# A change to a kernel

A Trainium2 kernel in raw Bass. Each change is traced through the code before it is run; then its result is given, and at the end why.

## The inputs

From the reference program:

~~~python
kernel_name = 'mk_conv_attn_hybrid_d4_conv_nchw512_r4_16571d'
~~~

The reference program's inputs, by name, type and shape:

~~~text
x: float32 [16, 128, 16, 16]
L0_conv_memory: float32 [256, 128]
L1_conv_w1: float32 [384, 128]
L1_conv_b1: float32 [384]
L1_conv_wa: float32 [128, 128]
L1_conv_ba: float32 [128]
L1_conv_wb: float32 [384, 128]
L1_conv_bb: float32 [384]
L1_conv_w2: float32 [128, 128]
L1_conv_b2: float32 [128]
L2_attn_wq: float32 [128, 128]
L2_attn_wk: float32 [128, 128]
L2_attn_wv: float32 [128, 128]
L2_attn_wo: float32 [128, 16]
L2_ffn_gate_w: float32 [16, 128]
L2_ffn_wg: float32 [16, 512, 128]
L2_ffn_wu: float32 [16, 512, 128]
L2_ffn_wd: float32 [16, 128, 512]
L2_ffn_swg: float32 [256, 128]
L2_ffn_swu: float32 [256, 128]
L2_ffn_swd: float32 [128, 256]
L3_attn_w_qkv: float32 [384, 128]
L3_attn_w_out: float32 [128, 128]
L3_ffn_W_router: float32 [128, 8]
L3_ffn_W1: float32 [8, 128, 512]
L3_ffn_b1: float32 [8, 512]
L3_ffn_W2: float32 [8, 512, 128]
L3_ffn_b2: float32 [8, 128]
~~~

## The kernel

This version passes the check below. Parts that the changes do not touch are left out, as marked.

~~~python
from contextlib import ExitStack
import concourse.bass as bass
from concourse import mybir
import numpy as np
F32 = mybir.dt.float32
BF16 = mybir.dt.bfloat16
I32 = mybir.dt.int32
U32 = mybir.dt.uint32
ALU = mybir.AluOpType
ACT = mybir.ActivationFunctionType
AX = mybir.AxisListType
P = 128
C = 128
B, HH, WW = 16, 16, 16
T = HH * WW
NT = B * T // P
MEM = 256
NH, HD = 8, 16
BH = B * NH
# ... lines 20 to 24 left out
    def sb(self, name, shape, dt=F32):
        return self.ctx.enter_context(self.nc.sbuf_tensor(name, shape, dt))
    def ps(self, name, shape, dt=F32):
        return self.ctx.enter_context(self.nc.psum_tensor(name, shape, dt))
    def sem(self, name):
        self.sems.append(self.nc.alloc_semaphore(name))
        return self.sems[-1]
# ... lines 32 to 35 left out
def in_turn(eng, n, depth, body):
    for j in range(min(depth, n)):
        body(j, j, True)
    if n > depth:
        assert n % depth == 0
# ... lines 41 to 46 stand in the diff
        mem_rows = s.sb("mem_rows", [P, 2, C])
        mem_sq = s.sb("mem_sq", [P, 2, C])
# ... lines 49 to 116 left out
        self.mv = s.sb(name + "_mv", [P, B, 2])
        self.both = s.sb(name + "_both", [P, 2, B])
# ... lines 119 to 125 left out
        self.summed = s.sem(name + "_summed")
        self.step = s.sem(name + "_step")
        self.rstd = s.sem(name + "_rstd")
def norm_vector(dve, g, keep, eps=1e-5):
# ... lines 130 to 178 left out
        added = s.sem("l0_added")
# ... lines 180 to 183 left out
            def image(b, u, early):
                if not early:
                    act.wait_ge(similar, b - 1)
                act.activation(xn[:, u].rearrange("p a b -> p (a b)"), keep.xc[:, b, :], ACT.Identity,
                               bias=keep.shift[:, bass.ds(b, 1)], scale=keep.rstd[:, bass.ds(b, 1)]).then_inc(normed, 1)
                act.wait_ge(normed, b + 1)
                act.activation(sq[:, u], xn[:, u], ACT.Square).then_inc(squared, 1)
                if not early:
                    act.wait_ge(looked, 6 * (b - 1))
                act.wait_ge(similar, b + 1)
                act.activation(length[:, u, :], ps_len[u][:, 0:2], ACT.Sqrt).then_inc(len_ready, 1)
# ... lines 195 to 198 left out
            def turn(b, u):
                pe.wait_ge(masked, 2 * (b + 1))
                for h in range(2):
                    last = pe.transpose(ps_row[u][:, h * P:(h + 1) * P], rowm[:, u, h, :], keep.ident[:])
                last.then_inc(turned, 1)
# ... lines 204 to 219 left out
            def image(b, u, early):
                pool.wait_ge(looked, 6 * b + 4)
                if not early:
                    pool.wait_ge(masked, 2 * (b - 1))
                pool.sem_inc(keep.waited)
                for h in range(2):
                    pool.indirect_dma_start(row[:, u, h, :], None, memory,
                                            bass.IndirectOffsetOnAxis(where[:, u, h, 0:1], 0)).then_inc(gathered[2 * u + h], 16)
# ... lines 228 to 268 left out
        self.bn, self.rstd, self.shift = keep.bn, keep.rstd2, keep.shift2
# ... lines 270 to 287 left out
        sums = s.sb("sums", [P, 5, B])
# ... lines 289 to 293 left out
        gate = s.sb("gate", [P, 3, B])
# ... lines 295 to 304 left out
        summed = s.sem("l1_summed")
# ... lines 306 to 410 left out
def shifted_convolution(nc, top, keep):
    with ExitStack() as ctx:
        s = Space(nc, ctx)
        w2g = s.sb("w2g", [P, 2, 3, C])
        both = s.sb("both", [P, 2, 5, C])
# ... lines 416 to 421 left out
        copied = s.sem("cv_copied")
        shifted = s.sem("cv_shifted")
# ... lines 424 to 429 stand in the diff
            def gate(b, u, early):
                if not early:
                    dve.wait_ge(joined, b - 1)
                for k in range(3):
                    dve.tensor_scalar(w2g[:, u, k, :], keep.w2t[:], keep.gate[:, k, bass.ds(b, 1)], None,
                                      ALU.mult).then_inc(gated, 1)
            def add(b, u, early):
                dve.wait_ge(shifted, b + 1)
                if not early:
# ... lines 439 to 469 stand in the diff
                pe.wait_ge(gated, 3 * b + 3)
                if not early:
                    pe.wait_ge(copied, 2 * (b - 1))
                for n in range(5):
                    last = pe.matmul(ps_both[u][:, n // 4, n % 4 * C:n % 4 * C + C], keep.w1s[:, n, :],
                                     w2g[:, u, GATE_OF_SHIFT[n], :], start=True, stop=True)
                last.then_inc(joined, 1)
            def shift(b, u, early):
                pe.wait_ge(copied, 2 * b + 2)
                if not early:
                    pe.wait_ge(added, b - 1)
                for n, (di, dj) in enumerate(SHIFTS):
                    last = pe.matmul(ps_z[u][:, 0:T], both[:, u, n, :], keep.pad[:, b, di:di + HH, dj:dj + WW],
                                     start=(n == 0), stop=(n == 4))
                last.then_inc(shifted, 1)
            def turn(b, u, early):
                pe.wait_ge(added, b + 1)
                if not early:
                    pe.wait_ge(stored, b - 1)
# ... lines 489 to 532 stand in the diff
        step = s.sem(name + "_step")
# ... lines 534 to 536 left out
        def _(act):
            act.wait_ge(step, 1)
# ... lines 539 to 550 stand in the diff
            dve.wait_ge(step, 2)
            dve.scalar_tensor_tensor(keep.tshift[:], mv[:, :, 0], -1.0, keep.tscale[:], ALU.mult, ALU.mult).then_inc(step, 1)
def soft_projections(nc, top, wqkv, wo, q_dram, keep):
    NG = 3 * NH
    with ExitStack() as ctx:
# ... lines 556 to 566 left out
        inv = s.sb("r_inv", [P, 2, NG])
# ... lines 568 to 582 left out
        summed = s.sem("r_summed")
        inverted = s.sem("r_inverted")
# ... lines 585 to 616 left out
        def _(act):
            def norm(j, u, early):
                if not early:
                    act.wait_ge(turned, j - 1)
                act.activation(xn[:, u, :], keep.t[:, j, :], ACT.Identity, bias=keep.tshift[:, bass.ds(j, 1)],
                               scale=keep.tscale[:, bass.ds(j, 1)]).then_inc(normed, 1)
            def exp(j, u, early):
                act.wait_ge(centred, j + 1)
                act.activation(e[:, u], e[:, u], ACT.Exp, scale=10.0).then_inc(exped, 1)
            def unpack(j, u, early):
                act.wait_ge(soft_turned, j + 1)
                act.activation(q_t[:, bass.ds(j * P, P)], ps_t[u][:, 0:P], ACT.Copy).then_inc(unpacked, 1)
                act.activation(keep.k_t[:, bass.ds(j * P, P)], ps_t[u][:, P:2 * P], ACT.Copy).then_inc(unpacked, 1)
# ... lines 630 to 636 stand in the diff
                dve.wait_ge(turned, j + 1)
# ... lines 638 to 640 left out
            def centre(j, u, early):
                q = ps_q[u][:, 0:3 * C].rearrange("p (g d) -> p g d", d=HD)
# ... lines 643 to 647 left out
                dve.tensor_tensor(e[:, u], q, peak[:, u, :, None].to_broadcast([P, NG, HD]), ALU.subtract).then_inc(centred, 1)
            def soften(j, u, early):
                dve.wait_ge(exped, j + 1)
                dve.tensor_reduce(total[:, u, :], e[:, u], AX.X, ALU.add).then_inc(summed, 1)
                dve.wait_ge(summed, j + 1)
                dve.reciprocal(inv[:, u, :], total[:, u, :]).then_inc(inverted, 1)
                dve.wait_ge(inverted, j + 1)
                if not early:
                    dve.wait_ge(soft_turned, j - 1)
                dve.tensor_tensor(soft[:, u], e[:, u], inv[:, u, :, None].to_broadcast([P, NG, HD]), ALU.mult).then_inc(softened, 1)
            def v_out(j, u, early):
# ... lines 659 to 665 stand in the diff
                pe.wait_ge(normed, j + 1)
                if not early:
                    pe.wait_ge(xt_ready, j - 1)
                pe.transpose(ps_x[u][:, 0:P], xn[:, u, :], keep.ident[:]).then_inc(turned, 1)
            def project(j, u, early):
# ... lines 671 to 674 left out
            def turn_soft(j, u, early):
# ... lines 676 to 678 left out
                for n in range(3):
                    last = pe.transpose(ps_t[u][:, n * P:(n + 1) * P], soft[:, u, n * NH:(n + 1) * NH, :], keep.ident[:])
                last.then_inc(soft_turned, 1)
            def mix(j, u, early):
                pe.wait_ge(unpacked, 3 * j + 3)
                if not early:
                    pe.wait_ge(v_ready, j - 1)
# ... lines 686 to 697 stand in the diff
        held = [s.sb(f"a_held{i}", [P, QUARTER, BH]) for i in range(4)]
        qx = s.sb("a_qx", [P, 2, QUARTER, NH])
        q_in = s.sb("a_q_in", [P, 4, QUARTER])
# ... lines 701 to 703 left out
        y = s.sb("a_y", [P, 2, T + 1])
# ... lines 705 to 712 stand in the diff
        ps_o = s.ps("a_ps_o", [P, 512])
# ... lines 714 to 717 left out
        scored = s.sem("a_scored")
        score_held = s.sem("a_score_held")
# ... lines 720 to 728 left out
        summed = s.sem("a_summed")
# ... lines 730 to 735 stand in the diff
        score_no = {}
        for q in range(4):
            for b in range(B):
                for k in range(chunks[q]):
                    score_no[q, b, k] = len(score_no)
        back_no = {}
        for g in range(NGROUP):
            for k in range(chunks[g // PER_Q]):
                back_no[g, k] = len(back_no)
        def before(no):
# ... lines 746 to 767 stand in the diff
                if g >= 2:
                    pe.wait_ge(scanned, GROUP * (g - 1))
                for i in range(GROUP):
                    for k in range(chunks[q]):
                        at = (i * chunks[q] + k) * P
                        last = pe.transpose(ps_row[g % 2][:, at // 512, at % 512:at % 512 + P],
                                            held[place[q][k]][:, GROUP * g % QUARTER + i, :], keep.ident[:])
                last.then_inc(row_turned, 1)
            def turn_back(g):
                q = g // PER_Q
                pe.wait_ge(exped, GROUP * (g + 1))
                for k in range(chunks[q]):
                    no = back_no[g, k]
                    if no >= 2:
                        a, d = before(no - 1)
                        if no % 2 == 0:
# ... lines 784 to 786 left out
                    for i in range(GROUP):
# ... lines 788 to 831 stand in the diff
                    no = back_no[g, k]
                    if no % 2 == 0:
                        act.wait_ge(back_turned, no + 1)
                        r = GROUP * g % QUARTER
                        act.activation(held[place[q][k]][:, r:r + GROUP, :].rearrange("p a b -> p (a b)"),
                                       ps_back[0][:], ACT.Copy).then_inc(back_act, 1)
            def exp(g):
                act.wait_ge(bias_ready, g + 1)
                for i in range(GROUP):
                    n = GROUP * g + i + 1
# ... lines 842 to 855 stand in the diff
            def scan(r):
                g, i = divmod(r, GROUP)
                nk = chunks[g // PER_Q]
# ... lines 859 to 866 left out
                at = i * nk * P
# ... lines 868 to 880 left out
            def back(g):
                q = g // PER_Q
                for k in range(chunks[q]):
                    no = back_no[g, k]
                    if no % 2 == 1:
                        dve.wait_ge(back_turned, no + 1)
# ... lines 887 to 903 stand in the diff
                    if g or i:
                        add_prior(GROUP * g + i - 1)
# ... lines 906 to 922 stand in the diff
                q, b = divmod(n, B)
                if n >= 4:
                    sp.wait_ge(qx_ready, n - 3)
                at = T * b + QUARTER * q
                sp.dma_start(q_in[:, n % 4, :], q_dram[:, at:at + QUARTER]).then_inc(q_loaded[n % 4], 16)
        @block.gpsimd
        def _(pool):
            def expand(q, b):
                n = B * q + b
                if n >= 2:
                    p, c = divmod(n - 2, B)
                    pool.wait_ge(scored, score_no[p, c, chunks[p] - 1] + 1)
                pool.wait_ge(q_loaded[n % 4], 16 * (n // 4 + 1))
                pool.tensor_tensor(qx[:, n % 2], q_in[:, n % 4, :, None].to_broadcast([P, QUARTER, NH]),
                                   keep.head8[:, None, :].to_broadcast([P, QUARTER, NH]), ALU.mult).then_inc(qx_ready, 1)
            def position(r):
# ... lines 939 to 951 stand in the diff
            pool.iota(iota_i[:], pattern=[[1, T]], base=0, channel_multiplier=0).then_inc(iota_ready, 1)
# ... lines 953 to 960 left out
            for g in range(NGROUP):
                if g + 1 < NGROUP:
                    for i in range(GROUP):
                        position(GROUP * (g + 1) + i)
                for q, b in scores_at(g):
# ... lines 966 to 977 stand in the diff
SLOTS = 80 * P
XR = 4
class Moe:
    def __init__(self, s, name, experts, swiglu):
        self.name, self.n, self.swiglu = name, experts, swiglu
        self.tiles = (B * T * TOPK // P + experts) // 2 * 2
        self.up = [s.sb(f"{name}_up{i}", [P, experts, HID]) for i in range(2 if swiglu else 1)]
        self.down = s.sb(f"{name}_down", [P, experts, KC, C])
# ... lines 986 to 988 left out
        self.slot = s.sb(f"{name}_slot", [P, NT, TOPK], U32)
# ... lines 990 to 993 left out
def load_experts(sp, m, up, down, b1=None, b2=None):
# ... lines 995 to 1003 left out
def route(nc, top, m, router, loads, xn, keep):
    E, N = m.n, NT * m.n
# ... lines 1006 to 1008 left out
        def sb(what, shape, dt=F32):
            return s.sb(f"{name}_{what}", shape, dt)
        def sem(what):
            return s.sem(f"{name}_{what}")
# ... lines 1013 to 1018 left out
        both = sb("both", [P, NT, E])
# ... lines 1020 to 1022 left out
        at = sb("at", [P, NT])
        inv = sb("inv", [P, NT])
# ... lines 1025 to 1030 left out
        before = sb("before", [P, P])
        count = sb("count", [P, E])
# ... lines 1033 to 1035 left out
        first = sb("first", [P, E])
# ... lines 1037 to 1044 left out
        step, exped, ranked = sem("step"), sem("exped"), sem("ranked")
# ... lines 1046 to 1073 left out
            def turn(j, u, early):
                pe.wait_ge(normed, 2 * j + 1)
                if not early:
                    pe.wait_ge(xt_ready, j - 1)
                pe.transpose(ps_x[u][:, 0:P], xs[:, u, :], keep.ident[:]).then_inc(turned, 1)
# ... lines 1079 to 1161 left out
def dispatch(nc, top, m, xs_dram, xn, shared, keep):
    with ExitStack() as ctx:
# ... lines 1164 to 1200 left out
        def _(act):
            def stage(j, u, early):
                if not early:
                    act.wait_ge(turned, j - 1)
                act.activation(xs[:, u, :], xn[:, j, :], ACT.Copy).then_inc(staged, 1)
            def silu(j, u, early):
# ... lines 1207 to 1210 left out
            def h_out(j, u, early):
                act.wait_ge(h_turned, j + 1)
# ... lines 1213 to 1219 stand in the diff
                dve.wait_ge(turned, j + 1)
                if not early:
                    dve.wait_ge(upped, j - 1)
                dve.tensor_copy(xt[:, u, :], ps_x[u][:, 0:P]).then_inc(xt_ready, 1)
            def multiply(j, u, early):
# ... lines 1225 to 1227 left out
                dve.tensor_tensor(hid[:, u, :], act_g[:, u, :], ps_u[u][:, H:2 * H], ALU.mult).then_inc(multiplied, 1)
            def add(j, u, early):
                dve.wait_ge(downed, j + 1)
                dve.tensor_tensor(keep.t[:, j, :], keep.t[:, j, :], ps_y[u][:, 0:C], ALU.add).then_inc(added, 1)
            lagged(dve, NT, 2, [(0, x_out), (1, multiply), (3, add)])
        @block.tensor
        def _(pe):
            def turn(j, u, early):
                pe.wait_ge(staged, j + 1)
                if not early:
                    pe.wait_ge(xt_ready, j - 1)
                pe.transpose(ps_x[u][:, 0:P], xs[:, u, :], keep.ident[:]).then_inc(turned, 1)
# ... lines 1240 to 1244 left out
            def turn_h(j, u, early):
# ... lines 1246 to 1251 left out
            def down_(j, u, early):
                pe.wait_ge(ht_ready, j + 1)
                if not early:
                    pe.wait_ge(added, j - 1)
                for k in range(HC):
# ... lines 1257 to 1263 stand in the diff
        s = Space(nc, ctx)
        xin = s.sb(f"{name}_xin", [P, XR, C])
# ... lines 1266 to 1269 left out
        yout = s.sb(f"{name}_yout", [P, XR, C])
# ... lines 1271 to 1276 left out
        stored = [s.sem(f"{name}_stored{i}") for i in range(XR)]
# ... lines 1278 to 1292 left out
            def store(j, u, early):
                pool.wait_ge(y_ready, j + 1)
                pool.dma_start(ys_dram[bass.ds(j * P, P), :], yout[:, u, :]).then_inc(stored[u], 16)
# ... lines 1296 to 1299 left out
        def _(pe):
            def turn(j, u, early):
                pe.wait_ge(loaded[u], 4 * (j - u) + 16)
                if not isinstance(j, int) or j:
                    pe.wait_ge(xt_ready, j)
                pe.transpose(ps_x[:, 0:P], xin[:, u, :], keep.ident[:]).then_inc(turned, 1)
# ... lines 1306 to 1313 left out
            def turn_h(j, u, early):
# ... lines 1315 to 1320 left out
            def down(j, u, early):
# ... lines 1322 to 1325 left out
                for k in range(KC):
                    last = pe.matmul(ps_y[:, 0:C], ht[:, u % 2, k, :], m.down[:, e, k, :], start=(k == 0), stop=(k == KC - 1))
                last.then_inc(downed, 1)
# ... lines 1329 to 1335 stand in the diff
                act.wait_ge(upped, j + 1)
                if not early:
                    act.wait_ge(hid_ready, j - 1)
                act.activation(act_g[:, u % 2, :], ps_g[u % 2][:], ACT.Silu).then_inc(silued, 1)
            def h_out(j, u, early):
                act.wait_ge(h_turned, j + 1)
                if not early:
# ... lines 1343 to 1349 stand in the diff
                dve.wait_ge(turned, j + 1)
                if not early:
                    dve.wait_ge(upped, j - 1)
                dve.tensor_copy(xt[:, u % 2, :], ps_x[:, 0:P]).then_inc(xt_ready, 1)
            def hidden(j, u, early):
                if not m.swiglu:
                    e = expert(dve, j)
                dve.wait_ge(silued if m.swiglu else upped, j + 1)
                if not early:
                    dve.wait_ge(h_turned, j - 1)
                if m.swiglu:
                    dve.tensor_tensor(hid[:, u % 2, :], act_g[:, u % 2, :], ps_u[u % 2][:], ALU.mult).then_inc(hid_ready, 1)
# ... lines 1362 to 1373 left out
            if not m.swiglu:
                dve.wait_ge(m.down_in, 16 * 4)
            lagged(dve, M, XR, [(0, x_out), (1, hidden), (3, y_out)])
def combine(nc, top, m, ys_dram, keep):
    name = m.name
    with ExitStack() as ctx:
        s = Space(nc, ctx)
# ... lines 1381 to 1386 stand in the diff
            for j in range(NT):
                if j >= 4:
                    pool.wait_ge(added, TOPK * (j - 3))
                for k in range(TOPK):
                    pool.indirect_dma_start(y[:, j % 4, k, :], None, ys_dram[0:m.tiles * P, :],
                                            bass.IndirectOffsetOnAxis(m.slot[:, j, k:k + 1], 0)).then_inc(fetched[j % 4][k], 16)
        @block.vector
        def _(dve):
            def tile(j, u, early):
                for k in range(TOPK):
                    dve.wait_ge(fetched[u][k], 4 * (j - u) + 16)
                    if k or not isinstance(j, int) or j:
# ... lines 1399 to 1404 stand in the diff
    most = max(lag + (UN - 1 if each else 0) for lag, each, _ in parts)
    span = 2 * UN
    first = -(-(most + span) // span) * span
    def step(base, u, static):
        for lag, each, body in parts:
            ahead, i = divmod(u - lag, UN)
            if not each and i:
                continue
            if static:
                if 0 <= ahead < B:
                    body(ahead, i, ahead % 2, ahead < 2)
            else:
                body(base + ahead, i, ahead % 2, False)
# ... lines 1418 to 1424 left out
def causal_attention(nc, top, wqk, wv, wout, keep):
    with ExitStack() as ctx:
# ... lines 1427 to 1441 left out
        inv = s.sb("c_inv", [P, 2, 2 * NH])
# ... lines 1443 to 1447 left out
        ps_o = s.ps("c_ps_o", [P, 512])
        ps_s = [s.ps(f"c_ps_s{i}", [P, 512]) for i in range(2)]
        ps_t = [s.ps(f"c_ps_t{i}", [P, 512]) for i in range(2)]
        (w_in, const, normed, turned, xt_ready, qk_done, v_done, qk_out, v_out, kx_ready, scored, peaked, centred,
         exped, e_turned, back_act, back_dve, weighed, inverted, o_ready, o_turned, ot_ready, y_done, added) = (
            s.sem("c_" + x) for x in ("w_in", "const", "normed", "turned", "xt_ready", "qk_done", "v_done", "qk_out",
# ... lines 1454 to 1459 stand in the diff
        def least(b, n):
# ... lines 1461 to 1503 left out
            def back(b, i, u, early):
                if i % 2 == 0:
                    act.wait_ge(e_turned, UN * b + i + 1)
                    if not early:
                        act.wait_ge(weighed, UN * b + i - 1)
                    elif UN * b + i >= 2:
                        act.wait_ge(weighed, UN * b + i - 1)
                    act.activation(pt[:, 0, :], ps_t[0][:], ACT.Copy).then_inc(back_act, 1)
# ... lines 1512 to 1518 left out
        def _(dve):
# ... lines 1520 to 1541 left out
            def back(b, i, u, early):
                if i % 2 == 1:
                    dve.wait_ge(e_turned, UN * b + i + 1)
                    if not early or UN * b + i >= 2:
                        dve.wait_ge(weighed, UN * b + i - 1)
                    dve.tensor_copy(pt[:, 1, :], ps_t[1][:]).then_inc(back_dve, 1)
            def o_norm(b, i, u, early):
                sums = ps_o[:, 0:2 * NH * (HD + 1)].rearrange("p (g d) -> p g d", d=HD + 1)
                dve.wait_ge(weighed, UN * b + UN)
                dve.reciprocal(inv[:, u, :], sums[:, :, HD]).then_inc(inverted, 1)
                dve.wait_ge(inverted, b + 1)
                if not early:
                    dve.wait_ge(o_turned, b - 1)
                dve.tensor_tensor(on[:, u], sums[:, :, 0:HD], inv[:, u, :, None].to_broadcast([P, 2 * NH, HD]), ALU.mult).then_inc(o_ready, 1)
            def add(b, i, u, early):
# ... lines 1557 to 1564 stand in the diff
            def turn_x(b, i, u, early):
# ... lines 1566 to 1574 left out
            def project(b, i, u, early):
# ... lines 1576 to 1587 left out
            def score(b, i, u, early):
                tile, h0, heads, keys = unit(i)
                n = UN * b + i
                if i == 0:
                    pe.wait_ge(kx_ready, b + 1)
                if not early or UN * b + i >= 2:
                    pe.wait_ge(centred, n - 1)
                pe.matmul(ps_s[i % 2][:], ident_b[:], mask[:, tile, :], start=True, stop=False)
                pe.matmul(ps_s[i % 2][:], q[:, u, tile * P:(tile + 1) * P], kx[:, u, h0:h0 + heads, 0:keys],
                          start=False, stop=True).then_inc(scored, 1)
# ... lines 1598 to 1639 left out
def hybrid(nc, a, out):
    q_dram = nc.dram_tensor("q_scratch", [P, B * T], F32, kind="Internal").ap()
    xs_dram = nc.dram_tensor("xs_scratch", [SLOTS, C], F32, kind="Internal").ap()
    ys_dram = nc.dram_tensor("ys_scratch", [SLOTS, C], F32, kind="Internal").ap()
    with ExitStack() as ctx:
        s = Space(nc, ctx)
        keep = Keep()
        keep.ident = s.sb("ident", [P, P])
# ... lines 1648 to 1653 stand in the diff
        with ExitStack() as conv:
# ... lines 1655 to 1657 left out
            keep.bn = s.sb("bn", [P, B, 6])
            keep.mem_t = s.sb("mem_t", [P, MEM])
            keep.rstd, keep.shift, keep.rstd2, keep.shift2 = (
# ... lines 1661 to 1674 left out
            keep.k_t = s.sb("k_t", [P, B * T])
            keep.vp = s.sb("vp", [P, NT, NH, HD + 1])
# ... lines 1677 to 1700 left out
        stored = s.sem("slots_stored")
        block = ctx.enter_context(nc.Block())
        rows = xs_dram.rearrange("(a p b) c -> a p (b c)", p=P, b=8)
# ... lines 1704 to 1715 left out
        image = s.sb("out_image", [P, 4, T])
# ... lines 1717 to 1719 left out
        stored = [s.sem(f"out_stored{i}") for i in range(4)]
# ... lines 1721 to 1731 left out
            def copy(b, u, early):
                dve.wait_ge(turned, b + 1)
                if not early:
                    dve.wait_ge(stored[u], 4 * (b - u))
                dve.tensor_copy(image[:, u, :], ps_t[u][:, 0:T]).then_inc(copied, 1)
# ... lines 1737 to 1739 left out
            def store(b, u, early):
                sp.wait_ge(copied, b + 1)
                sp.dma_start(out[b].rearrange("c h w -> c (h w)"), image[:, u, :]).then_inc(stored[u], 16)
# ... lines 1743 to 1780 left out
~~~

## The check

Each version is built for the chip and then run in the instruction-level simulator with its race detector on. The run must end, and the outputs must be finite and agree with the reference within bounds. A version can fail by a data race, a semaphore race, a deadlock, NaN or inf, wrong values, a read of memory that it has not written, or a refusal by the build. The simulator fills memory that was never written with NaN and refuses most reads of bytes that still belong to an earlier tile.

## Change 1, to the kernel above

~~~diff
--- before.py
+++ after.py
@@ -41,6 +41,21 @@
         with eng.Fori(1, n // depth) as i:
             for u in range(depth):
                 body(i * depth + u, u, False)
+def lagged(eng, n, depth, parts):
+    most = max(lag for lag, _ in parts)
+    first = -(-(most + depth) // depth) * depth
+    assert n % depth == 0 and n > first
+    def step(k, slot, early_steps):
+        for lag, body in parts:
+            if not early_steps or 0 <= k - lag < n:
+                body(k - lag, (slot - lag) % depth, early_steps and k - lag < depth)
+    for k in range(first):
+        step(k, k, True)
+    with eng.Fori(first // depth, n // depth) as i:
+        for u in range(depth):
+            step(i * depth + u, u, False)
+    for k in range(n, n + most):
+        step(k, k, True)
 def prepare_and_first_norm(nc, top, x, memory, keep):
     with ExitStack() as ctx:
         s = Space(nc, ctx)
@@ -424,6 +439,7 @@
         added = s.sem("cv_added")
         turned = s.sem("cv_turned")
         stored = s.sem("cv_stored")
+        counted = s.sem("cv_counted")
         block = ctx.enter_context(nc.Block())
         @block.vector
         def _(dve):
@@ -439,31 +455,24 @@
                     dve.wait_ge(turned, b - 1)
                 dve.scalar_tensor_tensor(xnew[:, u].rearrange("p a b -> p (a b)"), ps_z[u][:, 0:T],
                                          keep.zbias[:, bass.ds(b, 1)], keep.xc[:, b, :], ALU.add, ALU.add).then_inc(added, 1)
-            gate(0, 0, True)
-            gate(1, 1, True)
-            add(0, 0, True)
-            gate(2, 0, False)
-            add(1, 1, True)
-            with dve.Fori(1, B // 2 - 1) as i:
-                gate(2 * i + 1, 1, False)
-                add(2 * i, 0, False)
-                gate(2 * i + 2, 0, False)
-                add(2 * i + 1, 1, False)
-            gate(B - 1, 1, False)
-            add(B - 2, 0, False)
-            add(B - 1, 1, False)
+            def count(b, u, early):
+                dve.wait_ge(stored, b + 1)
+                for h in range(2):
+                    dve.bn_stats(keep.tbn[:, 2 * b + h, :], keep.t[:, 2 * b + h, :]).then_inc(counted, 1)
+            lagged(dve, B, 2, [(3, count), (0, gate), (2, add)])
         @block.scalar
         def _(act):
-            def image(b, u, early):
+            def copy(b, u, early):
                 act.wait_ge(joined, b + 1)
                 if not early:
                     act.wait_ge(shifted, b - 1)
                 act.activation(both[:, u, 0:4, :], ps_both[u][:, 0, :].rearrange("p (a b) -> p a b", b=C), ACT.Copy).then_inc(copied, 1)
                 act.activation(both[:, u, 4, :], ps_both[u][:, 1, 0:C], ACT.Copy).then_inc(copied, 1)
+            def store(b, u, early):
                 act.wait_ge(turned, b + 1)
                 act.activation(keep.t[:, bass.ds(2 * b, 2), :], ps_t[u][:, 0:T].rearrange("p (a b) -> p a b", b=C),
                                ACT.Copy).then_inc(stored, 1)
-            in_turn(act, B, 2, image)
+            lagged(act, B, 2, [(3, store), (1, copy)])
         @block.tensor
         def _(pe):
             def join(b, u, early):
@@ -489,44 +498,10 @@
                 for h in range(2):
                     last = pe.transpose(ps_t[u][:, h * P:(h + 1) * P], xnew[:, u, h, :], keep.ident[:])
                 last.then_inc(turned, 1)
-            join(0, 0, True)
-            join(1, 1, True)
-            shift(0, 0, True)
-            turn(0, 0, True)
-            join(2, 0, False)
-            shift(1, 1, True)
-            turn(1, 1, True)
-            with pe.Fori(1, B // 2 - 1) as i:
-                join(2 * i + 1, 1, False)
-                shift(2 * i, 0, False)
-                turn(2 * i, 0, False)
-                join(2 * i + 2, 0, False)
-                shift(2 * i + 1, 1, False)
-                turn(2 * i + 1, 1, False)
-            join(B - 1, 1, False)
-            shift(B - 2, 0, False)
-            turn(B - 2, 0, False)
-            shift(B - 1, 1, False)
-            turn(B - 1, 1, False)
-def lagged(eng, n, depth, parts):
-    most = max(lag for lag, _ in parts)
-    first = -(-(most + depth) // depth) * depth
-    assert n % depth == 0 and n > first
-    def step(k, slot, early_steps):
-        for lag, body in parts:
-            if not early_steps or 0 <= k - lag < n:
-                body(k - lag, (slot - lag) % depth, early_steps and k - lag < depth)
-    for k in range(first):
-        step(k, k, True)
-    with eng.Fori(first // depth, n // depth) as i:
-        for u in range(depth):
-            step(i * depth + u, u, False)
-    for k in range(n, n + most):
-        step(k, k, True)
+            lagged(pe, B, 2, [(3, turn), (0, join), (2, shift)])
 def token_stats(nc, top, keep, name, eps=1e-5):
     with ExitStack() as ctx:
         s = Space(nc, ctx)
-        bn = s.sb(name + "_bn", [P, NT, 6])
         mv = s.sb(name + "_mv", [P, NT, 2])
         var = s.sb(name + "_var", [P, NT])
         counted = s.sem(name + "_counted")
@@ -539,12 +514,9 @@
             act.activation(keep.tscale[:], var[:], ACT.Sqrt).then_inc(rooted, 1)
         @block.vector
         def _(dve):
-            with dve.Fori(0, NT) as j:
-                dve.bn_stats(bn[:, j, :], keep.t[:, j, :]).then_inc(counted, 1)
+            for j in range(NT):
+                dve.bn_aggr(mv[:, j, :], keep.tbn[:, j, :]).then_inc(counted, 1)
             dve.wait_ge(counted, NT)
-            for j in range(NT):
-                dve.bn_aggr(mv[:, j, :], bn[:, j, :]).then_inc(counted, 1)
-            dve.wait_ge(counted, 2 * NT)
             dve.tensor_scalar(var[:], mv[:, :, 1], eps, None, ALU.add).then_inc(step, 1)
             dve.wait_ge(rooted, 1)
             dve.reciprocal(keep.tscale[:], keep.tscale[:]).then_inc(step, 1)
@@ -630,7 +602,7 @@
                 if not early:
                     act.wait_ge(mixed, j - 1)
                 act.activation(vt[:, u, :], ps_t[u][:, 2 * P:3 * P], ACT.Copy).then_inc(unpacked, 1)
-            lagged(act, NT, 2, [(0, norm), (2, unpack), (1, exp)])
+            lagged(act, NT, 2, [(8, unpack), (5, exp), (0, norm)])
         @block.vector
         def _(dve):
             def x_out(j, u, early):
@@ -659,7 +631,7 @@
                 dve.wait_ge(mixed, j + 1)
                 dve.tensor_copy(keep.vp[:, j, :, 0:HD], ps_v[u][:, 0:C].rearrange("p (h d) -> p h d", d=HD)).then_inc(v_ready, 1)
             dve.wait_ge(spread, 7)
-            lagged(dve, NT, 2, [(1, x_out), (2, soften), (1, centre), (3, v_out)])
+            lagged(dve, NT, 2, [(10, v_out), (6, soften), (4, centre), (2, x_out)])
         @block.tensor
         def _(pe):
             def turn(j, u, early):
@@ -686,12 +658,13 @@
                 pe.matmul(ps_v[u][:, 0:C], vt[:, u, :], wod[:], start=True, stop=True).then_inc(mixed, 1)
             pe.wait_ge(w_in, 32)
             pe.wait_ge(spread, 7)
-            lagged(pe, NT, 2, [(1, turn), (2, turn_soft), (1, project), (2, mix)])
+            lagged(pe, NT, 2, [(9, mix), (7, turn_soft), (3, project), (1, turn)])
 QUARTER = 64
 GROUP = 4
 NGROUP = T // GROUP
 PER_Q = QUARTER // GROUP
 ZR = 3
+PAIRS = B // 2
 def rosa_attention(nc, top, q_dram, keep):
     with ExitStack() as ctx:
         s = Space(nc, ctx)
@@ -705,8 +678,8 @@
         z = s.sb("a_z", [P, ZR, GROUP, T])
         peak = s.sb("a_peak", [P, 2, GROUP])
         bias = s.sb("a_bias", [P, 2, GROUP])
-        inv = s.sb("a_inv", [P, 2, NH])
-        o = s.sb("a_o", [P, 2, NH, HD])
+        inv = s.sb("a_inv", [P, 2, 2, NH])
+        o = s.sb("a_o", [P, 2, 2, NH, HD])
         ps_row = [s.ps(f"a_ps_row{i}", [P, 2, 512]) for i in range(2)]
         ps_back = [s.ps(f"a_ps_back{i}", [P, 512]) for i in range(2)]
         ps_score = s.ps("a_ps_score", [P, 512])
@@ -730,6 +703,7 @@
         inverted = s.sem("a_inverted")
         scaled = s.sem("a_scaled")
         added = s.sem("a_added")
+        counted = s.sem("a_counted")
         block = ctx.enter_context(nc.Block())
         place = [[0], [1], [2, 3], [0, 1]]
         chunks = [1, 1, 2, 2]
@@ -746,22 +720,24 @@
             return (no + 1) // 2, no // 2
         def sums_at(g):
             q, i = divmod(g, PER_Q)
-            return [(q - 1, 2 * (i - 2) + n) for n in range(2)] if q >= 1 and 2 <= i < 10 else []
+            return [(q - 1, i - 2)] if q >= 1 and 2 <= i < 2 + PAIRS else []
         def scores_at(g):
             q, i = divmod(g, PER_Q)
-            return [(q + 1, 2 * (i - 6) + n) for n in range(2)] if q < 3 and 6 <= i < 14 else []
-        last_sums = [(3, b) for b in range(B)]
+            return [(q + 1, b) for b in range(B) if 2 + 3 * b // 4 == i] if q < 3 else []
+        def score_items_at(g):
+            items = [(q, b, k) for q, b in scores_at(g) for k in range(chunks[q])]
+            return items[:1], items[1:]
+        last_sums = [(3, m) for m in range(PAIRS)]
         @block.tensor
         def _(pe):
-            def score(q, b):
+            def score(q, b, k):
                 n = B * q + b
                 pe.wait_ge(qx_ready, n + 1)
-                for k in range(chunks[q]):
-                    no = score_no[q, b, k]
-                    if no:
-                        pe.wait_ge(score_held, no)
-                    pe.matmul(ps_score[:], keep.k_t[:, (2 * b + k) * P:(2 * b + k + 1) * P],
-                              qx[:, n % 2], start=True, stop=True).then_inc(scored, 1)
+                no = score_no[q, b, k]
+                if no:
+                    pe.wait_ge(score_held, no)
+                pe.matmul(ps_score[:], keep.k_t[:, (2 * b + k) * P:(2 * b + k + 1) * P],
+                          qx[:, n % 2], start=True, stop=True).then_inc(scored, 1)
             def turn_rows(g):
                 q = g // PER_Q
                 pe.wait_ge(score_held, score_no[q, B - 1, chunks[q] - 1] + 1)
@@ -788,44 +764,49 @@
                         last = pe.transpose(ps_back[no % 2][:, i * P:(i + 1) * P],
                                             z[:, g % ZR, i, k * P:(k + 1) * P], keep.ident[:])
                     last.then_inc(back_turned, 1)
-            def weigh(q, b):
-                n = B * q + b
-                if b == 0:
+            def weigh(q, m):
+                n = PAIRS * q + m
+                if m == 0:
                     a, d = before(back_no[PER_Q * q + PER_Q - 1, chunks[q] - 1] + 1)
                     pe.wait_ge(back_act, a)
                     pe.wait_ge(back_dve, d)
                 if n:
                     pe.wait_ge(scaled, n)
                 rows = slice(QUARTER * (q % 2), QUARTER * (q % 2) + QUARTER)
-                for h in range(NH):
-                    for k in range(chunks[q]):
-                        last = pe.matmul(ps_o[rows, h * (HD + 1):(h + 1) * (HD + 1)], held[place[q][k]][:, :, NH * b + h],
-                                         keep.vp[:, 2 * b + k, h, :], start=(k == 0), stop=(k == chunks[q] - 1))
+                for i in range(2):
+                    b = 2 * m + i
+                    for h in range(NH):
+                        at = (NH * i + h) * (HD + 1)
+                        for k in range(chunks[q]):
+                            last = pe.matmul(ps_o[rows, at:at + HD + 1], held[place[q][k]][:, :, NH * b + h],
+                                             keep.vp[:, 2 * b + k, h, :], start=(k == 0), stop=(k == chunks[q] - 1))
                 last.then_inc(summed, 1)
             for b in range(B):
-                score(0, b)
+                score(0, b, 0)
             turn_rows(0)
             for g in range(NGROUP):
+                first, others = score_items_at(g)
                 if g + 1 < NGROUP:
                     turn_rows(g + 1)
+                for item in first:
+                    score(*item)
+                for q, m in sums_at(g):
+                    weigh(q, m)
                 if g >= 1:
                     turn_back(g - 1)
-                for q, b in sums_at(g):
-                    weigh(q, b)
-                for q, b in scores_at(g):
-                    score(q, b)
+                for item in others:
+                    score(*item)
             turn_back(NGROUP - 1)
-            for q, b in last_sums:
-                weigh(q, b)
+            for q, m in last_sums:
+                weigh(q, m)
         @block.scalar
         def _(act):
-            def hold(q, b):
-                for k in range(chunks[q]):
-                    act.wait_ge(scored, score_no[q, b, k] + 1)
-                    if q == 3:
-                        act.wait_ge(summed, B + b + 1)
-                    act.activation(held[place[q][k]][:, :, NH * b:NH * b + NH],
-                                   ps_score[:].rearrange("p (t h) -> p t h", h=NH), ACT.Copy).then_inc(score_held, 1)
+            def hold(q, b, k):
+                act.wait_ge(scored, score_no[q, b, k] + 1)
+                if q == 3:
+                    act.wait_ge(summed, PAIRS + b // 2 + 1)
+                act.activation(held[place[q][k]][:, :, NH * b:NH * b + NH],
+                               ps_score[:].rearrange("p (t h) -> p t h", h=NH), ACT.Copy).then_inc(score_held, 1)
             def back(g):
                 q = g // PER_Q
                 for k in range(chunks[q]):
@@ -842,14 +823,18 @@
                     act.activation(z[:, g % ZR, i, 0:n], z[:, g % ZR, i, 0:n], ACT.Exp, bias=bias[:, g % 2, i:i + 1],
                                    scale=10.0).then_inc(exped, 1)
             for b in range(B):
-                hold(0, b)
+                hold(0, b, 0)
             act.wait_ge(cleared, 2)
             for g in range(NGROUP):
-                if g >= 1:
-                    back(g - 1)
-                for q, b in scores_at(g):
-                    hold(q, b)
+                first, others = score_items_at(g)
+                if g >= 2:
+                    back(g - 2)
+                for item in first:
+                    hold(*item)
                 exp(g)
+                for item in others:
+                    hold(*item)
+            back(NGROUP - 2)
             back(NGROUP - 1)
         @block.vector
         def _(dve):
@@ -887,17 +872,24 @@
                         r = GROUP * g % QUARTER
                         dve.tensor_copy(held[place[q][k]][:, r:r + GROUP, :].rearrange("p a b -> p (a b)"),
                                         ps_back[1][:]).then_inc(back_dve, 1)
-            def scale(q, b):
-                n = B * q + b
+            def scale(q, m):
+                n = PAIRS * q + m
                 rows = slice(QUARTER * (q % 2), QUARTER * (q % 2) + QUARTER)
-                sums = ps_o[rows, 0:NH * (HD + 1)].rearrange("p (h d) -> p h d", d=HD + 1)
+                sums = ps_o[rows, 0:2 * NH * (HD + 1)].rearrange("p (i h d) -> p i h d", i=2, d=HD + 1)
                 dve.wait_ge(summed, n + 1)
-                dve.reciprocal(inv[rows, n % 2, :], sums[:, :, HD]).then_inc(inverted, 1)
+                dve.reciprocal(inv[rows, n % 2], sums[:, :, :, HD]).then_inc(inverted, 1)
                 dve.wait_ge(inverted, n + 1)
                 if n >= 2:
                     dve.wait_ge(added, n - 1)
-                dve.tensor_tensor(o[rows, n % 2], sums[:, :, 0:HD],
-                                  inv[rows, n % 2, :, None].to_broadcast([QUARTER, NH, HD]), ALU.mult).then_inc(scaled, 1)
+                dve.tensor_tensor(o[rows, n % 2], sums[:, :, :, 0:HD],
+                                  inv[rows, n % 2, :, :, None].to_broadcast([QUARTER, 2, NH, HD]), ALU.mult).then_inc(scaled, 1)
+            def count(q, m):
+                if q % 2 == 0:
+                    return
+                dve.wait_ge(added, PAIRS * q + m + 1)
+                for b in (2 * m, 2 * m + 1):
+                    j = 2 * b + q // 2
+                    dve.bn_stats(keep.tbn[:, j, :], keep.t[:, j, :]).then_inc(counted, 1)
             for g in range(NGROUP):
                 for i in range(GROUP):
                     scan(GROUP * g + i)
@@ -906,17 +898,23 @@
                     if i == 0 and g:
                         dve.wait_ge(peaked, GROUP * g)
                         dve.tensor_scalar(bias[:, (g - 1) % 2, :], peak[:, (g - 1) % 2, :], -10.0, None, ALU.mult).then_inc(bias_ready, 1)
+                    if i == 1:
+                        for q, m in (sums_at(g - 1) if g else []):
+                            scale(q, m)
                 if g >= 2:
                     back(g - 2)
-                for q, b in (sums_at(g - 1) if g else []):
-                    scale(q, b)
+                for q, m in (sums_at(g - 3) if g >= 3 else []):
+                    count(q, m)
             add_prior(T - 1)
             dve.wait_ge(peaked, T)
             dve.tensor_scalar(bias[:, (NGROUP - 1) % 2, :], peak[:, (NGROUP - 1) % 2, :], -10.0, None, ALU.mult).then_inc(bias_ready, 1)
             back(NGROUP - 2)
             back(NGROUP - 1)
-            for q, b in last_sums:
-                scale(q, b)
+            for q, m in last_sums:
+                scale(q, m)
+                if m:
+                    count(q, m - 1)
+            count(3, PAIRS - 1)
         @block.sync
         def _(sp):
             for n in range(4 * B):
@@ -939,13 +937,14 @@
                 if r >= 4:
                     pool.wait_ge(peaked, r - 3)
                 pool.tensor_scalar(prior[:, r % 4, 0:r + 1], iota[:, 0:r + 1], 1.0 / (r + 1), None, ALU.mult).then_inc(prior_ready, 1)
-            def add(q, b):
-                n = B * q + b
+            def add(q, m):
+                n = PAIRS * q + m
                 rows = slice(QUARTER * (q % 2), QUARTER * (q % 2) + QUARTER)
                 pool.wait_ge(prior_ready, priors)
                 pool.wait_ge(qx_ready, expanded)
                 pool.wait_ge(scaled, n + 1)
-                at = keep.t[rows, 2 * b + q // 2, :].rearrange("p (h d) -> p h d", d=HD)
+                j = 4 * m + q // 2
+                at = keep.t[rows, j:j + 3:2, :].rearrange("p i (h d) -> p i h d", d=HD)
                 pool.tensor_tensor(at, at, o[rows, n % 2], ALU.add).then_inc(added, 1)
             pool.memset(z[:].rearrange("p a b c -> p (a b c)"), 0.0).then_inc(cleared, 1)
             pool.memset(y[:].rearrange("p a b -> p (a b)"), 0.0).then_inc(cleared, 1)
@@ -966,12 +965,12 @@
                     expand(q, b)
                 priors = min(GROUP * (g + 2), T)
                 expanded = B + sum(len(scores_at(i)) for i in range(g + 1))
-                for q, b in (sums_at(g - 1) if g else []):
-                    add(q, b)
-                    pool.wait_ge(added, B * q + b + 1)
-            for q, b in last_sums:
-                add(q, b)
-                pool.wait_ge(added, B * q + b + 1)
+                for q, m in (sums_at(g - 1) if g else []):
+                    add(q, m)
+                    pool.wait_ge(added, PAIRS * q + m + 1)
+            for q, m in last_sums:
+                add(q, m)
+                pool.wait_ge(added, PAIRS * q + m + 1)
 TOPK = 2
 HID = 512
 KC = HID // P
@@ -1213,7 +1212,7 @@
                 if not early:
                     act.wait_ge(downed, j - 1)
                 act.activation(ht[:, u], ps_h[u][:, 0:H].rearrange("p (a b) -> p a b", b=P), ACT.Copy).then_inc(ht_ready, 1)
-            lagged(act, NT, 2, [(0, stage), (2, h_out), (1, silu)])
+            lagged(act, NT, 2, [(0, stage), (1, silu), (2, h_out)])
         @block.vector
         def _(dve):
             def x_out(j, u, early):
@@ -1257,7 +1256,7 @@
                     last = pe.matmul(ps_y[u][:, 0:C], ht[:, u, k, :], wd[:, k, :], start=(k == 0), stop=(k == HC - 1))
                 last.then_inc(downed, 1)
             pe.wait_ge(w_in, 32)
-            lagged(pe, NT, 2, [(0, turn), (2, turn_h), (1, up_), (3, down_)])
+            lagged(pe, NT, 2, [(0, turn), (1, up_), (2, turn_h), (3, down_)])
 def experts(nc, top, m, xs_dram, ys_dram, keep):
     name, M = m.name, m.tiles
     with ExitStack() as ctx:
@@ -1329,7 +1328,7 @@
             for lot in range(2):
                 pe.wait_ge(m.up_in[lot], 16 * len(m.up))
             pe.wait_ge(m.down_in, 16 * (2 if m.swiglu else 4))
-            lagged(pe, M, XR, [(0, turn), (2, turn_h), (1, up), (3, down)])
+            lagged(pe, M, XR, [(0, turn), (1, up), (2, turn_h), (3, down)])
         @block.scalar
         def _(act):
             def silu(j, u, early):
@@ -1343,7 +1342,7 @@
                     act.wait_ge(downed, j - 1)
                 act.activation(ht[:, u % 2], ps_h[u % 2][:].rearrange("p (a b) -> p a b", b=P),
                                ACT.Copy if m.swiglu else ACT.Relu).then_inc(ht_ready, 1)
-            lagged(act, M, XR, [(2, h_out), (1, silu)] if m.swiglu else [(2, h_out)])
+            lagged(act, M, XR, [(1, silu), (2, h_out)] if m.swiglu else [(2, h_out)])
         @block.vector
         def _(dve):
             def x_out(j, u, early):
@@ -1381,6 +1380,7 @@
         y = s.sb(f"{name}_y", [P, 4, TOPK, C])
         fetched = [[s.sem(f"{name}_fetched{u}_{k}") for k in range(TOPK)] for u in range(4)]
         added = s.sem(f"{name}_added")
+        counted = s.sem(f"{name}_counted")
         block = ctx.enter_context(nc.Block())
         @block.gpsimd
         def _(pool):
@@ -1399,6 +1399,8 @@
                         dve.wait_ge(added, TOPK * j + k)
                     dve.scalar_tensor_tensor(keep.t[:, j, :], y[:, u, k, :], m.weight[:, k, bass.ds(j, 1)],
                                              keep.t[:, j, :], ALU.mult, ALU.add).then_inc(added, 1)
+                dve.wait_ge(added, TOPK * (j + 1))
+                dve.bn_stats(keep.tbn[:, j, :], keep.t[:, j, :]).then_inc(counted, 1)
             in_turn(dve, NT, 4, tile)
 UN = 6
 def timetable(eng, parts):
@@ -1454,6 +1456,7 @@
                                       "v_out", "kx_ready", "scored", "peaked", "centred", "exped", "e_turned",
                                       "back_act", "back_dve", "weighed", "inverted", "o_ready", "o_turned",
                                       "ot_ready", "y_done", "added"))
+        counted = s.sem("c_counted")
         block = ctx.enter_context(nc.Block())
         def unit(i):
             return (0, 4 * i, 4, P) if i < 2 else (1, 2 * (i - 2), 2, T)
@@ -1557,8 +1560,11 @@
                 rows = keep.t[:, bass.ds(2 * b, 2), :]
                 dve.wait_ge(y_done, b + 1)
                 dve.tensor_tensor(rows, rows, ps_v[:, 0:2 * C].rearrange("p (a b) -> p a b", b=C), ALU.add).then_inc(added, 1)
+                dve.wait_ge(added, b + 1)
+                for h in range(2):
+                    dve.bn_stats(keep.tbn[:, 2 * b + h, :], keep.t[:, 2 * b + h, :]).then_inc(counted, 1)
             dve.wait_ge(const, 5)
-            timetable(dve, [(1, False, x_out), (3, False, v), (9, True, back), (7, True, centre), (16, False, o_norm),
+            timetable(dve, [(1, False, x_out), (3, False, v), (7, True, centre), (9, True, back), (16, False, o_norm),
                             (18, False, add)])
         @block.tensor
         def _(pe):
@@ -1648,6 +1654,7 @@
         keep.ones = s.sb("ones", [P, P])
         keep.waited = s.sem("waited")
         keep.t = s.sb("tokens", [P, NT, C])
+        keep.tbn = s.sb("tbn", [P, NT, 6])
         keep.tscale = s.sb("tscale", [P, NT])
         keep.tshift = s.sb("tshift", [P, NT])
         keep.head8 = s.sb("head8", [P, NH])
~~~

### Trace

1. The diff, hunk by hunk.
 - `lagged` moves up unchanged.
 - Convolution: DVE, ACT and PE go to `lagged`; `count` is added, writing `keep.tbn`; sem `cv_counted`.
 - `token_stats`: local `bn` and the `bn_stats` loop go; `bn_aggr` reads `keep.tbn`.
 - `soft_projections`: longer lags on three engines, lists reordered, largest lag first.
 - `rosa_attention`: image pairs in `ps_o`, `inv`, `o`; new `sums_at`, `scores_at`, split score items; ACT `back(g - 2)`; `scale` moves to i == 1; `count` added.
 - `dispatch`, `experts`: list order only.
 - `combine`, `causal_attention`: `bn_stats` after the add; `centre` listed before `back`.
 - `hybrid`: persistent `tbn` [P, 32, 6].

2. `lagged` bounds. Convolution: most 3, first = 6, B = 16, so the Fori covers k = 6..15 and the tail 16..18. Soft: DVE most 10 gives first 12; PE most 9 gives 12; ACT most 8 gives 10; n = 32. In the Fori the smallest item is first − most ≥ 2, so passing early = False is right there. Slot `(slot - lag) % 2` is the parity of the item. Closed.

3. Convolution. At step k: DVE count(k-3), gate(k), add(k-2); ACT store(k-3), copy(k-1); PE turn(k-3), join(k), shift(k-2). Does DVE block itself, with count placed before gate? At k = 3, count(0) waits `stored` 1, from store(0) at ACT step 3, which waits `turned` 1, from turn(0) first in PE step 3, which waits `added` 1, from DVE step 2. Earlier PE work is join(2) (gate(2), DVE step 2) and shift(0) at step 2 (copy(0), ACT step 1). Nothing in that chain needs gate(3). At k = 10: count(7) needs add(7), DVE step 9; ACT copy(8) at step 9 needs `joined` 9 and `shifted` 7, both PE step 8. Tail k = 18: count(15), store(15), turn(15), with add(15) at 17. No cycle.
 Buffers: copy waits `shifted` b-1 for `both`, add waits `turned` b-1 for `xnew`, turn waits `stored` b-1 for `ps_t`, join waits `copied` 2(b-1). Each releases item b-2 of the same slot. `count` reads `keep.t` after `stored` b+1.

4. Soft projections, step of item j: norm j, turn j+1, x_out j+2, project j+3, centre j+4, exp j+5, soften j+6, turn_soft j+7, unpack j+8, mix j+9, v_out j+10. Every producer is one step earlier. Releases: norm(j) needs turn(j-2), step j-1; turn needs x_out(j-2), step j; soften needs turn_soft(j-2), step j+5; unpack needs mix(j-2), step j+7; mix needs v_out(j-2), step j+8. Does centre(j) overwrite `e[:, u]` before soften(j-2) reads it? Both fall in DVE step j+4, and the list has `(6, soften), (4, centre)`, so soften is queued first. The wait inside centre is among lines left out; an added wait on `softened` j-1 would be met by that earlier instruction.

5. Rosa shapes. `ps_o` uses 2·8·17 = 272 fp32, within one 512-word bank. `at = (8i+h)*17`, 17 wide; the view `"p (i h d)"` matches. The matmul groups run one after another; the Trainium skill's PSUM page says `first_mm` clears written bits and not data, so finished columns survive a later `start`. `o[rows, n % 2]` is [64, 2, 8, 16] and `inv[..., None]` broadcasts to it: three free dims beside the partition. The DVE instruction has one PSUM tensor input. Pool touches only `o` and `keep.t`, both SBUF. `j:j+3:2` with j = 4m + q//2 gives tiles 2b + q//2 for b = 2m, 2m+1; last stop 28+1+3 = 32, in bounds.

6. Rosa counts. `sums_at`: i = 2..9 gives m = 0..7. `scores_at`: 2 + 3b//4 gives 2,2,3,4,5,5,6,7,8,8,9,10,11,11,12,13, all 16 images, at most two in a group. `summed`, `scaled`, `added` now count pairs, n = 8q+m. `hold` for q = 3 waits `PAIRS + b//2 + 1`, i.e. weigh(1, b//2), the reader of those columns of `held[1]`; the q = 0 readers of `held[0]` are earlier on PE. It runs in group i = 2+b//2 ≤ 2+3b//4, so never after the hold's own group.

7. Deadlock at g = 34, where score(3,0,0) and weigh(1,0) meet. PE: turn_rows(35) needs `scanned` 136, through DVE group 33. Then score(3,0,0) needs Pool's expand, behind position(143), which waits `peaked` 140, from add_prior(139) at DVE group 35, i = 0. Can DVE reach there? Group 34 ends with back(32), from turn_back(32) at PE 33, which needs exp(32); its bias comes at DVE 33. scan(140) needs row group 35, just turned; `z[2]`, used last by group 32, turned back at PE 33, is needed only by add_prior(140). So expand runs, score issues, and weigh(1,0) follows before anything asks for the hold. Its m == 0 wait needs the backs through group 31: ACT does back(30) at g = 32, DVE back(31) at the end of 33. Then ACT hold passes and exp(34) runs. Is exp(34) needed earlier? turn_back(33) needs only exp(33). No cycle.

8. Middle trip with sums, g = 36: weigh(1,2) needs `scaled` 10, from scale(1,1) at DVE 36, i = 1, which needs weigh(1,1) at PE 35 and `added` 8. PE 35's first score needs only DVE 36, i = 0, which precedes i = 1. The i = 1 placement is therefore safe. Other score items come after turn_back, and all but the first of them need holds that ACT issues after exp(g); exp(g) needs bias at DVE g+1, i = 0, whose rows are turned first in PE g. expand of a second image waits for the image two before, scored in an earlier group.

9. `back(g - 2)` on ACT: turn_back(g-1) reusing `ps_back` needs at the latest group g-2, which ACT copies at the start of g, before any hold. End: g = 63 does back(61), then back(62), back(63) after the loop. turn_back(62) is in PE 63, turn_back(63) after it; all are covered.

10. `count(q, m)` runs only for odd q: q = 1 covers tiles 2b, q = 3 tiles 2b+1. It waits `added` 8q+m+1, and Pool waits each add in turn, so both row halves have landed. At DVE g it takes sums_at(g-3), added in Pool iteration g-2. The last is count(3, 7). All 32 columns of `tbn` are written.

11. `token_stats`: `counted` reaches 32 from 32 `bn_aggr`, then the wait. Writers of `tbn` exist in convolution, rosa, combine and causal, each after its final write to `keep.t`, with waits `TOPK * (j + 1)` and `b + 1` before `bn_stats`. The call order in `hybrid` is left out.

12. MoE order: PE turn(k), up(k-1), turn_h(k-2), down(k-3). up needs the hidden or multiply product of k-3, turn_h that of k-2 from DVE step k-1, neither needing the reverse order. ACT silu(k-1) waits on up(k-1), which PE now issues before turn_h. Causal: centre(n) ahead of back(n-2) matters only if something needed by centre(n) waits on back(n-2); score(n) waits `centred` n-1. The remaining centre waits are left out.

13. Space in rosa, bytes per partition. Persistent: 512+512+16384+768+128+128+32 = 18464. `k_t` and `vp` 33792. `held` 131072, qx 4096, q_in 1024, y 2056, z 12288, peak and bias 64, inv 128, o 2048. Sum 205032. Lines 701 to 703 are left out; `prior` with four rows of 256 and two iotas would be 6144, giving 211176 against about 212992. Growth is 1856. It fits on that estimate, narrowly, and hidden allocations prevent certainty.

14. Weighing: no ordering fault was found. The riskiest access is hold(3, b) over `held[1]`, closed by `act.wait_ge(summed, PAIRS + b // 2 + 1)` with weigh issued in or before that group. The residual risk is SBUF space and the left-out waits. The forecast is a pass.

Verdict before the run: it passes the check (chance of passing: 77 in 100).

### Result

The version passed the check.

## Why change 1 passed

A near version failed with a data race:

~~~text
PsumBankConflict: PSUM bank conflict (core 0): DVE READ(a_ps_o) and the earlier PE WRITE(a_ps_o) both use PSUM bank 7, partitions 0-31, and nothing orders them: the earlier instruction is PE instruction #726 and engine DVE is only synchronized with PE instructions through #718.
Prior Instruction I-2606 :  PE Matmult out=[dt.float32@a_ps_o_set+119:[[512, 64], [1, 17]]] in=[dt.float32@vp_set+935:[[4352, 128], [1, 17]], dt.float32@a_held0_set+31:[[8192, 128], [128, 64]]] start_tensor_calc=True stop_tensor_calc=True tile_size=(128, 64) tile_position=(0, 0)  update:S[a_summed]++1
[cut]
~~~

From that version to this one (the hunks that bear on the fault; 10 others are left out):

~~~diff
--- before.py
+++ after.py
@@ -665,5 +665,5 @@
 PER_Q = QUARTER // GROUP
 ZR = 3
-O_SLOTS = 3
+PAIRS = B // 2
 def rosa_attention(nc, top, q_dram, keep):
     with ExitStack() as ctx:
@@ -765,18 +765,20 @@
                                             z[:, g % ZR, i, k * P:(k + 1) * P], keep.ident[:])
                     last.then_inc(back_turned, 1)
-            def weigh(q, b):
-                n = B * q + b
-                if b == 0:
+            def weigh(q, m):
+                n = PAIRS * q + m
+                if m == 0:
                     a, d = before(back_no[PER_Q * q + PER_Q - 1, chunks[q] - 1] + 1)
                     pe.wait_ge(back_act, a)
                     pe.wait_ge(back_dve, d)
-                if n >= O_SLOTS:
-                    pe.wait_ge(scaled, n - O_SLOTS + 1)
-                at = n % O_SLOTS * NH * (HD + 1)
+                if n:
+                    pe.wait_ge(scaled, n)
                 rows = slice(QUARTER * (q % 2), QUARTER * (q % 2) + QUARTER)
-                for h in range(NH):
-                    for k in range(chunks[q]):
-                        last = pe.matmul(ps_o[rows, at + h * (HD + 1):at + (h + 1) * (HD + 1)], held[place[q][k]][:, :, NH * b + h],
-                                         keep.vp[:, 2 * b + k, h, :], start=(k == 0), stop=(k == chunks[q] - 1))
+                for i in range(2):
+                    b = 2 * m + i
+                    for h in range(NH):
+                        at = (NH * i + h) * (HD + 1)
+                        for k in range(chunks[q]):
+                            last = pe.matmul(ps_o[rows, at:at + HD + 1], held[place[q][k]][:, :, NH * b + h],
+                                             keep.vp[:, 2 * b + k, h, :], start=(k == 0), stop=(k == chunks[q] - 1))
                 last.then_inc(summed, 1)
             for b in range(B):
@@ -871,22 +873,22 @@
                         dve.tensor_copy(held[place[q][k]][:, r:r + GROUP, :].rearrange("p a b -> p (a b)"),
                                         ps_back[1][:]).then_inc(back_dve, 1)
-            def scale(q, b):
-                n = B * q + b
+            def scale(q, m):
+                n = PAIRS * q + m
                 rows = slice(QUARTER * (q % 2), QUARTER * (q % 2) + QUARTER)
-                at = n % O_SLOTS * NH * (HD + 1)
-                sums = ps_o[rows, at:at + NH * (HD + 1)].rearrange("p (h d) -> p h d", d=HD + 1)
+                sums = ps_o[rows, 0:2 * NH * (HD + 1)].rearrange("p (i h d) -> p i h d", i=2, d=HD + 1)
                 dve.wait_ge(summed, n + 1)
-                dve.reciprocal(inv[rows, n % 2, :], sums[:, :, HD]).then_inc(inverted, 1)
+                dve.reciprocal(inv[rows, n % 2], sums[:, :, :, HD]).then_inc(inverted, 1)
                 dve.wait_ge(inverted, n + 1)
                 if n >= 2:
                     dve.wait_ge(added, n - 1)
-                dve.tensor_tensor(o[rows, n % 2], sums[:, :, 0:HD],
-                                  inv[rows, n % 2, :, None].to_broadcast([QUARTER, NH, HD]), ALU.mult).then_inc(scaled, 1)
-            def count(q, b):
+                dve.tensor_tensor(o[rows, n % 2], sums[:, :, :, 0:HD],
+                                  inv[rows, n % 2, :, :, None].to_broadcast([QUARTER, 2, NH, HD]), ALU.mult).then_inc(scaled, 1)
+            def count(q, m):
                 if q % 2 == 0:
                     return
-                j = 2 * b + q // 2
-                dve.wait_ge(added, B * q + b + 1)
-                dve.bn_stats(keep.tbn[:, j, :], keep.t[:, j, :]).then_inc(counted, 1)
+                dve.wait_ge(added, PAIRS * q + m + 1)
+                for b in (2 * m, 2 * m + 1):
+                    j = 2 * b + q // 2
+                    dve.bn_stats(keep.tbn[:, j, :], keep.t[:, j, :]).then_inc(counted, 1)
             for g in range(NGROUP):
                 for i in range(GROUP):
~~~

The easiest place to break is `ps_o`, one PSUM tensor whose 272 fp32 columns, two images, are written by PE and read by DVE. Now `weigh` waits `if n: pe.wait_ge(scaled, n)` before writing pair n, so the read of pair n-1 has ended. `scale` waits `dve.wait_ge(summed, n + 1)`, so its own pair is complete. PE and DVE thus alternate on the bank.

The near version cut the same bank into three slots and waited only `pe.wait_ge(scaled, n - O_SLOTS + 1)`. Its message names PE #726, writing at offset 119 with `a_held0` column 31. That is b = 3, h = 7, so n = 3, slot 0, columns 0 to 135, and the wait is only `scaled` 1. The DVE read was synchronized only through #718, eight matmuls earlier, the last of n = 2. The reader is therefore likely `scale(0, 2)`, in slot 2: disjoint columns of the same bank, partitions 0-31.

The deciding rule is on the Trainium skill's PSUM page, and the message applies it: two engines on one bank and quadrant collide whatever the address. Slots within a bank do not separate them. The lag and `bn_stats` rewrites elsewhere also passed this run.

On a chip. No chip run of this version is shown, and a pass in the simulator leaves that open.

The trace in hindsight. The forecast was right. Steps 7 and 8 carried it by following the rosa engines through groups 34 to 36; step 8 uses `scaled` 10 for `weigh(1,2)`, the wait that also guards `ps_o`. 

The gap is in step 5: it fits `ps_o` in one bank and closes the accumulation bits, but never asks whether DVE reads that bank while PE writes the next pair. Step 14 names `held[1]` as the riskiest access instead.

Step 4's centre wait, step 12's release waits and step 13's left-out allocations rested on unprinted lines. The pass settles the space doubt for the build, and that no deadlock or race was reported in this run.

To carry over. When a PSUM tensor within one bank is reused between PE and DVE, check that PE's wait covers every earlier DVE read of that bank and quadrant, not only the read of the same column slot.
